# A change to a kernel

A Trainium2 kernel in Tile for eight cores. Each change is traced through the code before it is run; then its result is given, and at the end why.

## The inputs

From the reference program:

~~~python
kernel_name = 'mk_adaln_d1_jaxref_r8_d39bb7'
~~~

The reference program's inputs, by name, type and shape, before any split over the cores:

~~~text
L0_attn_x: bfloat16 [4, 1024, 128]
L0_attn_w_qkv: bfloat16 [384, 128]
L0_attn_w_proj: bfloat16 [128, 128]
L0_attn_b_proj: bfloat16 [128]
L0_ffn_g1: bfloat16 [128]
L0_ffn_g2: bfloat16 [128]
L0_ffn_wq: bfloat16 [128, 1024]
L0_ffn_wk: bfloat16 [128, 256]
L0_ffn_wv: bfloat16 [128, 256]
L0_ffn_wo: bfloat16 [1024, 128]
L0_ffn_router_w: bfloat16 [128, 8]
L0_ffn_router_b: bfloat16 [8]
L0_ffn_w1: bfloat16 [8, 128, 256]
L0_ffn_w2: bfloat16 [8, 128, 256]
L0_ffn_w3: bfloat16 [8, 256, 128]
L0_c: bfloat16 [4, 128]
L0_wmod: bfloat16 [128, 768]
~~~

## The kernel

This version passes the check below. Parts that the changes do not touch are left out, as marked.

~~~python
import numpy as np
import concourse.bass as bass
from concourse import mybir
from concourse.libnrt import (
    PhysicalAddress,
    get_dma_mask_from_physical,
    logical_to_physical_core_id,
)
DT = mybir.dt
F32, F32R, F16, BF16, U32 = DT.float32, DT.float32r, DT.float16, DT.bfloat16, DT.uint32
ACT = mybir.ActivationFunctionType
ALU = mybir.AluOpType
AX = mybir.AxisListType
ET = mybir.EngineType
CHIP = [list(range(8))]
SHIFT = 15.0
GROUPS = [[0], [1, 7], [2, 6], [3, 5], [4]]
def input_shard_spec():
    return {
        "L0_attn_x": (("core_a", "core_b"), None, None),
        "L0_c": (("core_a", "core_b"), None),
    }
def _tables():
    inv = 10000.0 ** (-np.arange(0, 64, 2, dtype=np.float32) / 64)
    d, j = np.meshgrid(np.arange(128), np.arange(4), indexing="ij")
    rope = np.zeros((2, 128, 4, 512), np.float32)
# ... lines 27 to 29 left out
        for slot in range(2):
# ... lines 31 to 39 left out
        for slot in range(2):
# ... lines 41 to 62 left out
    t32[:, 128:144] = np.tile(np.arange(8), 2)[None]
# ... lines 64 to 67 left out
def kernel(tc, ins, outs):
# ... lines 69 to 75 left out
    with ExitStack() as es:
        sb = es.enter_context(tc.tile_pool(name="sb", bufs=1))
        ps = es.enter_context(tc.tile_pool(name="ps", bufs=1, space=bass.MemoryType.PSUM))
        wk_pool = es.enter_context(tc.tile_pool(name="wk", bufs=2))
        def S(shape, dt, name, **kw):
            return sb.tile(shape, dt, name=name, **{"tag": name, **kw})
        def W(shape, dt, tag, bufs=2):
            return wk_pool.tile(shape, dt, name=tag, tag=tag, bufs=bufs)
        turn = [0]
        def P1(name, tag=None):
            if tag is None:
                turn[0] += 1
                tag = "op"[turn[0] % 2]
            return ps.tile([128, 512], F32, name=name, tag=tag, bufs=2)
        def P2(name):
            return ps.tile([128, 2, 512], F32, name=name, tag="S", bufs=2)
        V, G, A, T = nc.vector, nc.gpsimd, nc.scalar, nc.tensor
        mm = T.matmul
        PE_, AC_, DV_, PO_ = ET.PE, ET.Activation, ET.DVE, ET.Pool
        dma = nc.sync.dma_start
# ... lines 96 to 102 left out
        dma(out=cT[:], in_=ins["L0_c"][0:1, :].rearrange("o c -> c o"))
        wmod = S([128, 768], BF16, "wmod")
        dma(out=wmod[:], in_=ins["L0_wmod"][:, :])
        dma(out=t32[:], in_=t32_d[:, :])
        wqkv = S([128, 3, 128], BF16, "wqkv")
        dma(out=wqkv[:], in_=ins["L0_attn_w_qkv"][:, :].rearrange("(t h) e -> h t e", t=3))
        wp = S([128, 128], BF16, "wp")
        dma(out=wp[:], in_=ins["L0_attn_w_proj"][:, :])
        xw = x[0, :, :].rearrange("(d k j) e -> k d j e", k=2, j=4)
        xo16 = S([128, 4, 128], BF16, "xo16")
        dma(out=xo16[:], in_=xw[bass.ds(par, 1)].rearrange("o d j e -> d (o j) e"))
        rows16 = S([128, 2, 128], BF16, "rows16")
        dma(out=rows16[:, 0, :], in_=ins["L0_attn_b_proj"][:].rearrange("(o e) -> o e", o=1).to_broadcast([128, 128]))
        dma(out=rows16[:, 1, :], in_=ins["L0_ffn_g2"][:].rearrange("(o e) -> o e", o=1).to_broadcast([128, 128]))
        gc16 = S([128, 2], BF16, "gc16")
        dma(out=gc16[:, 0:1], in_=ins["L0_ffn_g1"][:].rearrange("(c o) -> c o", o=1))
        dma(out=gc16[:, 1:2], in_=ins["L0_ffn_g2"][:].rearrange("(c o) -> c o", o=1))
        wk = S([128, 256], BF16, "wk")
        dma(out=wk[:], in_=ins["L0_ffn_wk"][:, :])
        wq = S([128, 1024], BF16, "wq")
        dma(out=wq[:], in_=ins["L0_ffn_wq"][:, :])
        wv = S([128, 256], BF16, "wv")
        dma(out=wv[:], in_=ins["L0_ffn_wv"][:, :])
        rope = S([128, 4, 512], F32, "rope")
        dma(out=rope[:], in_=rope_d[:, :, :, :][bass.ds(par, 1)].rearrange("o q s u -> q (o s) u"))
        t16 = S([128, 1152], F16, "t16")
        dma(out=t16[:], in_=t16_d[:, :, :][bass.ds(pid, 1)].rearrange("o q u -> q (o u)"))
# ... lines 130 to 133 left out
        dma(out=wo[0:64, :, 0:128], in_=wov)
        dma(out=wo[64:127, :, 0:128], in_=wov[0:63])
        dma(out=wo[127:128, :, :], in_=rrow_d[:, :, :])
        rw16 = S([128, 8], BF16, "rw16")
        dma(out=rw16[:], in_=ins["L0_ffn_router_w"][:, :])
        rb16 = S([128, 8], BF16, "rb16")
        dma(out=rb16[:], in_=ins["L0_ffn_router_b"][:].rearrange("(o e) -> o e", o=1).to_broadcast([128, 8]))
        w1 = S([128, 8, 256], BF16, "w1")
        dma(out=w1[:], in_=ins["L0_ffn_w1"][:, :, :].rearrange("x c h -> c x h"))
        w2 = S([128, 8, 256], BF16, "w2")
        dma(out=w2[:], in_=ins["L0_ffn_w2"][:, :, :].rearrange("x c h -> c x h"))
        w3 = S([128, 8, 2, 128], BF16, "w3")
        dma(out=w3[:], in_=ins["L0_ffn_w3"][:, :, :].rearrange("x (b q) e -> q x b e", q=128))
        identf = t32[:, 0:128]
        iota0 = t32[:, 128:144]
        iota1 = t32[:, 144:160]
        identb = S([128, 128], BF16, "identb")
        ones16 = S([128, 128], F16, "ones16")
        onesb = S([128, 128], BF16, "onesb")
        mhalf = S([128, 8], F32, "mhalf")
        shiftb = S([128, 1], F32, "shiftb")
        id2 = S([128, 64], F16, "id2")
        wqs = S([128, 1024], BF16, "wqs")
        wks = S([128, 256], BF16, "wks")
        G.memset(mhalf[:], -0.5)
        G.memset(onesb[:], 1.0)
        G.memset(wo[0:127, :, 128:129], 0.0)
        warm = S([128, 1], F32, "warm")
        idle = S([128, 512], BF16, "idle")
        G.memset(idle[:], 0.0)
        def keep_warm(n, tag=None):
            p = P1("pidle", tag)
            for _ in range(n):
                mm(p[:], lhsT=idle[:, 0:128], rhs=idle[:], start=True, stop=True)
        V.memset(shiftb[:], -SHIFT)
        A.activation(warm[:], shiftb[:], ACT.Exp)
        V.memset(ones16[:], 1.0)
        def row(r):
            return r.rearrange("q (o e) -> q o e", o=1).to_broadcast([128, 4, 128])
        st1 = S([128, 8, 6], F32, "st1")
        mv1 = S([128, 8, 2], F32, "mv1")
        rs1 = S([128, 8], F32, "rs1")
        nb1 = S([128, 8], F32, "nb1")
        xn = S([128, 8, 128], F32, "xn")
        def ln_stats(a):
            for t in range(a, a + 4):
                V.bn_stats(st1[:, t, :], xb16[:, t, :])
                V.bn_aggr(mv1[:, t, :], st1[:, t, :])
        def ln_apply(a):
            for t in range(a, a + 4):
                if t % 4 == 3:
                    A.activation(xn[:, t, :], xb16[:, t, :], ACT.Identity, bias=nb1[:, t : t + 1], scale=rs1[:, t : t + 1])
                else:
                    V.tensor_scalar(xn[:, t, :], xb16[:, t, :], mv1[:, t, 0:1], rs1[:, t : t + 1], ALU.subtract, ALU.mult)
        cf = S([128, 1], F32, "cf")
        ce = S([128, 1], F32, "ce")
        A.activation(ce[:], cT[:], ACT.Exp, scale=-1.0)
        V.tensor_scalar(ce[:], ce[:], 1.0, None, ALU.add)
        V.reciprocal(ce[:], ce[:])
        V.tensor_tensor(cf[:], cT[:], ce[:], op=ALU.mult)
        sl = S([128, 2], BF16, "sl")
        V.tensor_copy(sl[:, 0:1], cf[:])
        V.tensor_tensor(sl[:, 1:2], cf[:], sl[:, 0:1], op=ALU.subtract)
        ln_stats(0)
        ln_stats(4)
        G.tensor_scalar(rs1[:], mv1[:, :, 1], 1e-5, None, ALU.add)
        G.tensor_tensor(rs1[:], rs1[:], mhalf[:], op=ALU.pow)
        pm = P1("pm")
        for i in range(6):
            mm(pm[:, 2 * i : 2 * i + 2], lhsT=wmod[:, 128 * i : 128 * i + 128], rhs=sl[:], start=True, stop=True)
        modT = S([128, 6], F32, "modT")
        V.tensor_reduce(modT[:], pm[:, 0:12].rearrange("c (i k) -> c i k", k=2), axis=AX.X, op=ALU.add)
        D1 = S([128, 1], F32, "D1")
        V.tensor_scalar(D1[:], modT[:, 1:2], 1.0, None, ALU.add)
        sa16 = S([128, 1], F16, "sa16")
        V.tensor_copy(sa16[:], modT[:, 0:1])
        G.tensor_copy(identb[:], identf)
# ... lines 211 to 217 left out
        pT = ps.tile([128, 2, 128], BF16, name="pT", tag="p", bufs=2)
# ... lines 219 to 222 left out
        wvT, wpT = wT[:, 0, :], wT[:, 1, :]
        pv = P1("pv")
        mm(pv[:, 0:1], lhsT=Ah[:], rhs=sa16[:], start=True, stop=True)
        mm(pv[:, 1:2], lhsT=wvT, rhs=sa16[:], start=True, stop=True)
        mm(pv[:, 128:256], lhsT=onesb[:], rhs=wpT, start=True, stop=True)
        avec = S([128, 2], F32, "avec")
        V.tensor_copy(avec[:], pv[:, 0:2])
        V.scalar_tensor_tensor(nb1[:], mv1[:, :, 0], -1.0, rs1[:], ALU.mult, ALU.mult)
        ln_apply(0)
        ln_apply(4)
        xTh = S([128, 1024], F16, "xTh")
        xTl = S([128, 1024], F16, "xTl")
        for hf in range(2):
            pt = P1("pxt")
            for t in range(4):
                T.transpose(pt[:, 128 * t : 128 * t + 128], xn[:, 4 * hf + t, :], identf)
# ... lines 239 to 282 left out
        for src, dst in ((wk, wks), (wq, wqs)):
# ... lines 284 to 292 left out
        G.tensor_tensor(g2gb[:], rows16[:, 1, :], gb, op=ALU.mult)
        G.tensor_scalar(g2gb[:], g2gb[:], float(np.sqrt(128.0)), None, ALU.mult)
        w3g = S([128, 8, 2, 128], F16, "w3g")
        G.tensor_tensor(w3g[:].rearrange("q x b e -> q (x b) e"), w3[:].rearrange("q x b e -> q (x b) e"), gb.rearrange("q (o e) -> q o e", o=1).to_broadcast([128, 16, 128]), op=ALU.mult)
        gathered = [S([128, 8, 256], BF16, f"gathered{half}") for half in range(2)]
        for g_ in gathered:
            G.memset(g_[:], 0.0)
        keep_warm(14)
        V1 = S([128, 8, 256], F32R, "V1")
        x1 = S([128, 4, 128], F32, "x1")
        eps_root = float(np.sqrt(128e-6))
        hhx = S([128, 4, 129], F32, "hhx")
        G.memset(hhx[:, :, 128:129], eps_root)
        hh = hhx[:, :, 0:128]
        tn = S([128, 4, 128], F32, "tn")
        tT = S([128, 2, 512], F16, "tT")
        tP = S([128, 2, 512], F16, "tP")
# ... lines 310 to 315 left out
        def values1(hf):
            pvv = P1("pvv", "o")
            for t in range(4):
                kb = 4 * hf + t
                for i, xt in enumerate((xTh, xTl)):
                    mm(pvv[:, 128 * t : 128 * t + 128], lhsT=xt[:, 128 * kb : 128 * kb + 128], rhs=wvT, start=(i == 0), stop=(i == 1))
            pvr = pvv[:].rearrange("q (t d) -> q t d", t=4)
            vs = V1[:, 4 * hf : 4 * hf + 4, :]
            A.copy(vs[:, :, 0:128], pvr)
            V.tensor_tensor(vs[:, :, 128:256], pvr, vs[:, :, 0:128].bitcast(F32), op=ALU.subtract)
        def scores1(j):
            qs = slice(128 * j, 128 * j + 128)
            sp = P2("s1")
            for hf in range(2):
                cs = slice(512 * hf, 512 * hf + 512)
                mm(sp[:, hf, :], lhsT=Qh[:, qs], rhs=xTh[:, cs], start=True, stop=False)
                mm(sp[:, hf, :], lhsT=Qh[:, qs], rhs=xTl[:, cs], start=False, stop=False)
                mm(sp[:, hf, :], lhsT=Ql[:, qs], rhs=xTh[:, cs], start=False, stop=True)
            V.tensor_reduce(mx[:, j : j + 1], sp[:], axis=AX.XY, op=ALU.max, negate=True)
            pe = W([128, 1024], F32, "pe1")
            A.activation(pe[:], sp[:].rearrange("q a b -> q (a b)"), ACT.Exp, bias=mx[:, j : j + 1], accum_out=rsum[:, j : j + 1])
            return pe
        def flip1(j, pe):
            PT = W([128, 8, 128], F32R, "PT1")
            for hf in range(2):
                pt = P1("ppt", "p")
                for t in range(4):
                    kb = 4 * hf + t
                    T.transpose(pt[:, 128 * t : 128 * t + 128], pe[:, 128 * kb : 128 * kb + 128], identf)
                dst = PT[:, 4 * hf : 4 * hf + 4, :]
                src = pt[:].rearrange("q (t k) -> q t k", t=4)
                if hf == 0:
                    A.copy(dst, src)
                else:
                    V.tensor_copy(dst, src)
            V.reciprocal(rsum[:, j : j + 1], rsum[:, j : j + 1])
            return PT
        def weigh1(j, PT):
            po = P1("po1", "o")
            for kb in range(8):
                mm(po[:, 0:256], lhsT=PT[:, kb, :], rhs=V1[:, kb, :], start=(kb == 0), stop=(kb == 7))
            ot = W([128, 128], F32, "ot1")
            on = W([128, 128], F32, "on1")
            A.activation(ot[:], po[:, 0:128], ACT.Copy, scale=rsum[:, j : j + 1])
            V.scalar_tensor_tensor(on[:], po[:, 128:256], rsum[:, j : j + 1], ot[:], ALU.mult, ALU.add)
            onh = W([128, 2, 128], F16, "onh1")
            A.copy(onh[:, 0, :], on[:])
            V.tensor_tensor(onh[:, 1, :], on[:], onh[:, 0, :], op=ALU.subtract)
            return onh
        def residual1(j, onh):
            p2 = P1("p2", "o")
            for i, (l, r) in enumerate(((0, 0), (0, 1), (1, 0))):
                mm(p2[:, 0:128], lhsT=onh[:, l, :], rhs=wpg[:, r, :], start=(i == 0), stop=(i == 2))
            c = slice(j, j + 1)
            V.tensor_tensor(x1[:, j, :], p2[:, 0:128], xbase[:, j, :], op=ALU.add)
            V.bn_stats(st2[:, j, :], x1[:, j, :])
            V.bn_aggr(mv2[:, j, :], st2[:, j, :])
            G.tensor_scalar(rs2[:, c], mv2[:, j, 1:2], 1e-5, None, ALU.add)
            G.tensor_tensor(rs2[:, c], rs2[:, c], mhalf[:, 0:1], op=ALU.pow)
            V.scalar_tensor_tensor(hh[:, j, :], x1[:, j, :], mv2[:, j, 0:1], cb1, ALU.subtract, ALU.mult)
        def norm2(j):
            c = slice(j, j + 1)
            V.scalar_tensor_tensor(hh[:, j, :], hh[:, j, :], rs2[:, c], sbr, ALU.mult, ALU.add)
            jk = W([128, 129], F32, "junk")
            A.activation(jk[:], hhx[:, j, :], ACT.Square, accum_out=ss2[:, c])
            G.tensor_tensor(ss2[:, c], ss2[:, c], mhalf[:, 0:1], op=ALU.pow)
        def turn2(j):
            V.tensor_scalar(tn[:, j, :], hh[:, j, :], ss2[:, j : j + 1], None, ALU.mult)
            pt = P1("ptt", "p")
            T.transpose(pt[:, 0:128], tn[:, j, :], identf)
            th = tT[:, 0, :].rearrange("c (d j) -> c j d", j=4)[:, j, :]
            tl = tT[:, 1, :].rearrange("c (d j) -> c j d", j=4)[:, j, :]
            A.activation(th, pt[:, 0:128], ACT.Copy, scale=g1c)
            V.scalar_tensor_tensor(tl, pt[:, 0:128], g1c, th, ALU.mult, ALU.subtract)
        with tc.manual_schedule(engines={PE_, AC_, DV_}):
            pes, PTs, onhs = {}, {}, {}
            for step in "S0 S1 V0 F0 V1 S2 F1 W0 S3 F2 W1 R0 F3 W2 R1 W3 N0 R2 N1 R3 I6 T0 N2 I4 T1 N3 I4 T2 I2 T3 I2".split():
                what, j = step[0], int(step[1])
                if what == "I":
                    keep_warm(j, "o")
                elif what == "S":
                    pes[j] = scores1(j)
                elif what == "V":
                    values1(j)
                elif what == "F":
                    PTs[j] = flip1(j, pes[j])
                elif what == "W":
                    onhs[j] = weigh1(j, PTs[j])
                elif what == "R":
                    residual1(j, onhs[j])
                elif what == "N":
                    norm2(j)
                else:
                    turn2(j)
        with tc.collective(replica_groups=CHIP, shared_outs=[tP[:]], sems=1, alternate_barrier_sems=True) as cc:
            for arm in tc.SwitchCoreId([ET.Pool], n=128):
                me = arm.pa.phys
                pa = PhysicalAddress.from_phys(me ^ 1)
                cc.remote_dma(tP[:], tT[:], remote_sem=cc.sems[0], pid=pa.pnc, routing_id=pa.rid, dma_engine_mask=get_dma_mask_from_physical(me, me ^ 1))
            cc.wait_inc(cc.sems[0], 16, acquire=[tP[:]])
        def rotary(p1, p2, slot, eng=None):
            c, s = rope[:, 2 * slot, :], rope[:, 2 * slot + 1, :]
            m1 = W([128, 512], F32, "m1", bufs=3)
            m2 = W([128, 512], F32, "m2")
            V.tensor_tensor(m1[:], p1[:], c, op=ALU.mult)
            V.tensor_tensor(m2[:], p2[:], s, op=ALU.mult)
            (eng or G).tensor_tensor(m1[:], m1[:], m2[:], op=ALU.add)
            return m1[:].rearrange("c (k u) -> c k u", u=64)
        def split(mv, hi, lo, eng=None):
            A.copy(hi, mv)
            (eng or G).tensor_tensor(lo, mv, hi, op=ALU.subtract)
        def proj(w, blk, t, tag):
            p = P1("pj", tag)
            for i in range(2):
                mm(p[:], lhsT=w[:, 128 * blk : 128 * blk + 128], rhs=t[:, i, :], start=(i == 0), stop=(i == 1))
            return p
        kh = S([128, 2, 8, 2, 64], F16, "kh")
        kl = S([128, 2, 8, 2, 64], F16, "kl")
        tB = S([128, 2, 8, 128], F16, "tB")
        def gather_t(slot, t, eng):
            for i in range(2):
                eng(tB[:, i, :, 64 * slot : 64 * slot + 64], t[:, i, :].rearrange("c (k u) -> c k u", u=64))
        def k_rot(m, slot, tag, eng):
            t = (tT, tP)[slot]
            return rotary(proj(wk, m, t, tag), proj(wks, m, t, tag), slot, eng)
        def k_split(mv, m, slot, eng=None):
            split(mv, kh[:, m, :, slot, :], kl[:, m, :, slot, :], eng)
        def attend_all(safe):
# ... lines 444 to 446 left out
            V.memset(va[:, :, :, 127:128].bitcast(F32), 1.0)
            def q_rot(blk, tag, eng):
                return rotary(proj(wq, blk, tT, tag), proj(wqs, blk, tT, tag), 0, eng)
            def q_split(mv, blk):
                split(mv, *(t[:, blk, :].rearrange("c (k u) -> c k u", u=64) for t in (qh, ql)))
            def values(kp, tag):
                p = P1("pvp", tag)
                for kk in range(2):
                    kb = 2 * kp + kk
                    for i in range(2):
                        mm(p[:, 256 * kk : 256 * kk + 256], lhsT=tB[:, i, kb, :], rhs=wv[:], start=(i == 0), stop=(i == 1))
                pr = p[:].rearrange("q (k h v) -> q k h v", k=2, h=4)
                dst = va[:, 2 * kp : 2 * kp + 2, :, :]
                A.copy(dst[:, :, :, 0:64], pr)
                V.tensor_tensor(dst[:, :, :, 64:127], pr[:, :, :, 0:63], dst[:, :, :, 0:63].bitcast(F32), op=ALU.subtract)
# ... lines 462 to 467 left out
            def row_max(blk):
                m = blk % 2
                D = S([128, 512], BF16, "Dmax")
# ... lines 471 to 487 left out
            def scores(blk, gi, D):
                m = blk % 2
                sp = P2("s2")
                parts, off = [], 0
                for kb in GROUPS[gi]:
                    parts.append((kb, off, 512 - 64 * kb))
                    off += 512 - 64 * kb
                for kb, o, n in parts:
                    qsl = slice(64 * kb, 512)
                    for ti, (kk, qq) in enumerate(terms):
                        for h, r in enumerate(halves):
                            mm(sp[:, h, o : o + n], lhsT=kk[r, m, kb, :, :].rearrange("c s u -> c (s u)"), rhs=qq[r, blk, qsl], start=(ti == 0), stop=False, skip_group_check=True)
                    if D is not None:
                        for h, r in enumerate(halves):
                            mm(sp[:, h, o : o + n], lhsT=ones16[r, :], rhs=D[r, qsl], start=False, stop=False, skip_group_check=True)
                    for h, r in enumerate(halves):
                        mm(sp[:, h, o : o + 64], lhsT=maskt[r, :], rhs=id2[r, :], start=False, stop=True, skip_group_check=True)
                pe = W([128, 2, 512], F32R, "pe2", bufs=3)
                if D is None:
                    A.activation(pe[:, :, 0:off], sp[:, :, 0:off], ACT.Exp, scale=0.125, bias=shiftb[:])
                else:
                    A.activation(pe[:, :, 0:off], sp[:, :, 0:off], ACT.Exp, scale=0.125)
                return parts, pe
            def weigh(blk, gi, parts, pe, oo):
                m = blk % 2
                for kb, o, n in parts:
                    for h in range(2):
                        mm(oo[h][:, 64 * kb : 512], lhsT=va[:, kb, 2 * m + h, :], rhs=pe[:, h, o : o + n], start=(kb == 0), stop=(gi == 4), skip_group_check=True)
            def evac(oo, last):
                res = [(W([128, 4, 128], BF16, "oh"), W([128, 4, 128], BF16, "ol")) for h in range(2)]
                srcs = [o[:].rearrange("c (d j) -> c j d", j=4) for o in oo]
                if last:
                    for h in range(2):
                        A.copy(res[h][0][:], srcs[h])
                    for h in range(2):
                        V.tensor_tensor(res[h][1][:], srcs[h], res[h][0][:], op=ALU.subtract)
                    return res
                fs = [W([128, 4, 128], F32, "of") for h in range(2)]
                V.tensor_copy(fs[0][:], srcs[0])
                A.copy(fs[1][:], srcs[1])
                for h in range(2):
                    V.tensor_copy(res[h][0][:], fs[h][:])
                    G.tensor_tensor(res[h][1][:], fs[h][:], res[h][0][:], op=ALU.subtract)
                return res
            def project(blk, h, pair, tag="p"):
                head = 2 * blk + h
                for jp in range(2):
                    py = P1("py", tag)
                    pyv = py[:, 0:258].rearrange("q (j e) -> q j e", j=2)
                    for jj in range(2):
                        for i, o_ in enumerate(pair):
                            mm(pyv[:, jj, :], lhsT=o_[:, 2 * jp + jj, :], rhs=wo[:, head, :], start=(i == 0), stop=(i == 1))
                    ri = rinv[:, head, 2 * jp : 2 * jp + 2]
                    V.reciprocal(ri, pyv[:, :, 128])
                    for jj in range(2):
                        j = 2 * jp + jj
                        base = hh if head == 0 else acc
                        V.scalar_tensor_tensor(acc[:, j, :], pyv[:, jj, 0:128], rinv[:, head, j : j + 1], base[:, j, :], ALU.mult, ALU.add)
# ... lines 546 to 548 left out
            with tc.manual_schedule(engines={PE_, AC_, DV_, PO_}):
                if not safe:
# ... lines 551 to 556 left out
                    k_split(k1, 0, 1, V)
                    gather_t(1, tP, V.tensor_copy)
                else:
                    q_split(q_rot(0, "p", V), 0)
                    Ds[0] = row_max(0)
                nxt = scores(0, 0, Ds.get(0))
                values(0, "p")
                values(3, "p")
                done, qv, kv = None, None, None
                for i, (n, blk, gi) in enumerate(items):
                    cur = nxt
                    if i + 1 < len(items):
                        n2, b2, g2 = items[i + 1]
                        if safe and g2 == 0:
                            Ds[b2] = row_max(b2)
                        nxt = scores(b2, g2, Ds.get(b2))
                    if gi == 0:
                        oo = (P1("oA", "o"), P1("oB", "o"))
                    if n == 0 and gi < 2:
                        values(1 + gi, "p")
                    weigh(blk, gi, *cur, oo)
                    if gi == 0:
                        if kv is not None:
                            k_split(*kv)
                            kv = None
                        if n < 7:
                            qv = q_rot(order[n + 1], "p", G)
                    if gi in (1, 2) and n > 0:
                        project(order[n - 1], gi - 1, done[gi - 1])
                    if gi == 2 and n < 7:
                        q_split(qv, order[n + 1])
                    if gi == 3 and n in (1, 2) and not safe:
                        kv = (k_rot(1, n - 1, "p", G), 1, n - 1)
                    if gi == 4:
                        done = evac(oo, n == 7)
                for h in range(2):
                    project(7, h, done[h], "po"[h])
            return accx, rinv
        ov = out[:, :, :].rearrange("b (d k h j) e -> h k d b (j e)", k=2, h=2, j=2)
        def moe(accx, rinv):
            acc = accx[:, :, 0:128]
            four = [128, 4, 2, 8]
            def over8(a):
                return a.rearrange("q j (k o) -> q j k o", o=1).to_broadcast(four)
            def over4(a):
                return a.rearrange("q (o k x) -> q o k x", o=1, k=2).to_broadcast(four)
            def flat(a):
                return a[:].rearrange("q j k x -> q j (k x)")
            yT = S([128, 512], F32, "yT")
            yT16 = S([128, 512], F16, "yT16")
            msq = S([128, 4], F32, "msq")
            rstd = S([128, 4], F32, "rstd")
            lg = S([128, 4, 8], F32, "lg")
            mx8 = S([128, 4, 8], F32, "mx8")
# ... lines 611 to 619 left out
            sc = S([128, 4, 2], F32, "sc")
            base = S([128, 4, 128], F32, "base")
            ag = S([128, 4, 128], F32, "ag")
            cum = S([128, 4, 16], F32, "cum")
            val = S([128, 4, 16], F32, "val")
            best = S([128, 4, 1], F32, "best")
            ohr = S([128, 4, 8], F16, "ohr")
            kept = S([128, 4, 16], F32, "kept")
            wy = S([128, 4], F32, "wy")
            wx = S([128, 4], F32, "wx")
            mk = S([128, 8, 512], F16, "mk", tag="b2")
            xm = S([128, 8, 512], F16, "xm", tag="b3")
            gm = S([128, 2, 8, 512], F16, "gm", tag="b1")
            fo = [S([128, 2, 128], BF16, f"fo{half}") for half in range(2)]
            G.memset(cnt[:], 0.0)
            with tc.manual_schedule(engines={PE_, AC_, DV_, PO_}):
# ... lines 636 to 646 left out
                V.scalar_tensor_tensor(okr[:], rflat, 1e28, okr[:], ALU.is_le, ALU.mult)
                V.tensor_reduce(oks[:], okr[:], axis=AX.X, op=ALU.add)
                V.tensor_scalar(cnt[:, 16:17], oks[:], 63.5, None, ALU.is_lt)
                pl = P1("pl", "o")
                for j in range(4):
                    mm(pl[:, 8 * j : 8 * j + 8], lhsT=yT[:, 128 * j : 128 * j + 128], rhs=rwf[:], start=True, stop=True)
                keep_warm(12)
                V.tensor_tensor(lg[:], pl[:, 0:32].rearrange("q (j x) -> q j x", j=4), r4.to_broadcast([128, 4, 8]), op=ALU.mult)
                V.tensor_tensor(lg[:], lg[:], rbf[:].rearrange("q (o x) -> q o x", o=1).to_broadcast([128, 4, 8]), op=ALU.add)
                for j in range(4):
                    V.max(mx8[:, j, :], lg[:, j, :])
                for j in range(4):
                    V.max_index(ix8[:, j, :], mx8[:, j, :], lg[:, j, :])
                V.tensor_tensor(oh[:], over4(iota0), over8(ix8[:, :, 0:2]), op=ALU.is_equal)
                with nc.allow_low_precision(reason="counts of at most four are exact"):
                    V.tensor_reduce(cnt[:, 0:16], oh[:].rearrange("q j k x -> q (k x) j"), axis=AX.X, op=ALU.add)
                V.tensor_tensor(sc[:, :, 0], mx8[:, :, 1], mx8[:, :, 0], op=ALU.subtract)
                A.activation(sc[:, :, 1], sc[:, :, 0], ACT.Exp)
                A.activation(warm[:], sc[:, 0, 0:1], ACT.Gelu)
                A.copy(yT16[:], yT[:])
                V.tensor_tensor(ohv[:], oh[:], over4(iota1), op=ALU.mult)
                V.tensor_copy(ohc[:, 0], oh[:, 0])
                V.tensor_scalar(sc[:, :, 0], sc[:, :, 1], 1.0, None, ALU.add)
                V.tensor_tensor(ohc[:, 1], ohc[:, 0], oh[:, 1], op=ALU.add)
                V.reciprocal(sc[:, :, 0], sc[:, :, 0])
                V.tensor_tensor(ohc[:, 2], ohc[:, 1], oh[:, 2], op=ALU.add)
                V.tensor_tensor(sc[:, :, 1], sc[:, :, 1], sc[:, :, 0], op=ALU.mult)
                V.tensor_tensor(ohc[:, 3], ohc[:, 2], oh[:, 3], op=ALU.add)
                V.tensor_tensor(ohs[:], oh[:], over8(sc[:]), op=ALU.mult)
                V.tensor_tensor(ohc[:, :, 1, :], ohc[:, :, 1, :], ohc[:, :, 0, :], op=ALU.add)
# ... lines 677 to 680 left out
            G.tensor_tensor(base[:], base[:], x1[:], op=ALU.add)
            G.tensor_tensor(ag[:], acc, row(g2gb[:]), op=ALU.mult)
            with tc.manual_schedule(engines={PE_, AC_, DV_}):
                pc = P1("pc", "p")
                for r in range(8):
                    cr = count[:, 128 * r : 128 * r + 128]
                    mm(pc[:, 0:16], lhsT=cr, rhs=call[:, r, 0:16], start=(r == 0), stop=False, skip_group_check=True)
                    mm(pc[:, 8:16], lhsT=cr, rhs=call[:, r, 0:8], start=False, stop=(r == 7), skip_group_check=True)
                keep_warm(6)
                mm(pc[:, 16:24], lhsT=onesb[:], rhs=call[:, :, 16], start=True, stop=True, skip_group_check=True)
                V.tensor_tensor(cum[:], flat(ohc), pc[:, 0:16].rearrange("q (o x) -> q o x", o=1).to_broadcast([128, 4, 16]), op=ALU.add)
                V.scalar_tensor_tensor(val[:], cum[:], 512.0, flat(ohv), ALU.is_lt, ALU.mult)
                V.tensor_reduce(best[:], val[:], axis=AX.X, op=ALU.max)
                for j in range(4):
                    V.tensor_scalar(ohr[:, j, :], iota1[:, 0:8], best[:, j, :], rstd[:, j : j + 1], ALU.is_equal, ALU.mult)
                badf = S([128, 1], F32, "badf")
                badi = S([128, 1], DT.int32, "badi")
                pab = [P2("pab") for _ in range(2)]
                def spread(e):
                    p = P1("pmk")
                    for j in range(4):
                        mm(p[:, 128 * j : 128 * j + 128], lhsT=ohr[:, j, e : e + 1].to_broadcast([128, 128]), rhs=identb[:], start=True, stop=True)
                    A.copy(mk[:, e, :], p[:])
                    V.tensor_tensor(xm[:, e, :], mk[:, e, :], yT16[:], op=ALU.mult)
                def hidden(hb, e):
                    for k, w in enumerate((w1, w2)):
                        mm(pab[hb][:, k, :], lhsT=w[:, e, 128 * hb : 128 * hb + 128], rhs=xm[:, e, :], start=(e == 0), stop=(e == 7))
                def gelu(hb, half):
                    cs = slice(256 * half, 256 * half + 256)
                    a1 = W([128, 256], F32, "a1", bufs=4)
                    gel = W([128, 256], F16, "gel", bufs=4)
                    A.copy(a1[:], pab[hb][:, 0, cs])
                    V.tensor_tensor(a1[:], a1[:], pab[hb][:, 1, cs], op=ALU.mult)
                    A.activation(gel[:], a1[:], ACT.Gelu)
                    return gel
                def select(hb, half, gel):
                    cs = slice(256 * half, 256 * half + 256)
                    for e in range(0, 8, 4):
                        V.tensor_tensor(gm[:, hb, e : e + 4, cs], mk[:, e : e + 4, cs], gel[:].rearrange("q (o t) -> q o t", o=1).to_broadcast([128, 4, 256]), op=ALU.mult)
                def output(hb, j):
                    for e in range(8):
                        mm(py[j][:, 0:128], lhsT=gm[:, hb, e, 128 * j : 128 * j + 128], rhs=w3g[:, e, hb, :], start=(hb == 0 and e == 0), stop=(hb == 1 and e == 7))
                spread(0)
                spread(1)
                for e in range(8):
                    if e + 2 < 8:
                        spread(e + 2)
                    hidden(0, e)
                V.scalar_tensor_tensor(kept[:], cum[:], 512.0, flat(ohs), ALU.is_lt, ALU.mult)
                V.tensor_reduce(badf[:], pc[:, 16:24], axis=AX.X, op=ALU.add)
                V.tensor_reduce(wy[:], kept[:], axis=AX.X, op=ALU.add)
                V.tensor_copy(badi[:], badf[:])
                for e in range(8):
                    hidden(1, e)
                gels = [gelu(0, half) for half in range(2)]
                V.tensor_scalar(wx[:], wy[:], -1.0, 1.0, ALU.mult, ALU.add)
                V.tensor_tensor(wy[:], wy[:], rstd[:], op=ALU.mult)
                for half in range(2):
                    select(0, half, gels[half])
                V.tensor_tensor(wx[:], wx[:], rstd[:], op=ALU.mult)
                V.tensor_tensor(wy[:], wy[:], msq[:], op=ALU.mult)
                for j in range(4):
                    V.scalar_tensor_tensor(base[:, j, :], ag[:, j, :], wx[:, j : j + 1], base[:, j, :], ALU.mult, ALU.add)
                py = [P1("py3") for _ in range(4)]
                for j in range(4):
                    output(0, j)
                gels = [gelu(1, half) for half in range(2)]
                for half in range(2):
                    select(1, half, gels[half])
                    for j in (2 * half, 2 * half + 1):
                        output(1, j)
                for half in range(2):
                    for jj in range(2):
                        j = 2 * half + jj
                        V.scalar_tensor_tensor(fo[half][:, jj, :], py[j][:, 0:128], wy[:, j : j + 1], base[:, j, :], ALU.mult, ALU.add)
            with tc.collective(replica_groups=CHIP, shared_outs=[g_[:] for g_ in gathered], sems=2, alternate_barrier_sems=True) as cc:
                for arm in tc.SwitchCoreId([ET.Pool], n=256):
                    lg_ = arm.logical
# ... lines 759 to 766 left out
                    if r == 0:
                        for half in range(2):
                            cc.wait_inc(cc.sems[half], 64, acquire=[gathered[half][:]])
            for half in range(2):
                for k in range(2):
# ... lines 772 to 778 left out
~~~

## The check

Each version is built for the chip and then run in the instruction-level simulator with its race detector on. The run must end, and the outputs must be finite and agree with the reference within bounds. A version can fail by a data race, a semaphore race, a deadlock, NaN or inf, wrong values, a read of memory that it has not written, or a refusal by the build. The simulator fills memory that was never written with NaN and refuses most reads of bytes that still belong to an earlier tile. Tile gives a tile its slot at its first write; tiles of one tag take their slots in the order in which the code first writes them, while other ready work may be reordered; a deadlock over slots is found when the kernel is built.

## Change 1, to the kernel above

~~~diff
--- before.py
+++ after.py
@@ -151,14 +151,18 @@
         ones16 = S([128, 128], F16, "ones16")
         onesb = S([128, 128], BF16, "onesb")
         mhalf = S([128, 8], F32, "mhalf")
+        warm = S([128, 1], F32, "warm")
+        warmp = S([128, 1], F32, "warmp")
+        onep = S([128, 1], F32, "onep")
+        V.memset(onep[:], 1.0)
         shiftb = S([128, 1], F32, "shiftb")
         id2 = S([128, 64], F16, "id2")
         wqs = S([128, 1024], BF16, "wqs")
         wks = S([128, 256], BF16, "wks")
         G.memset(mhalf[:], -0.5)
+        G.tensor_tensor(warmp[:], onep[:], mhalf[:, 0:1], op=ALU.pow)
         G.memset(onesb[:], 1.0)
         G.memset(wo[0:127, :, 128:129], 0.0)
-        warm = S([128, 1], F32, "warm")
         idle = S([128, 512], BF16, "idle")
         G.memset(idle[:], 0.0)
         def keep_warm(n, tag=None):
@@ -179,7 +183,10 @@
             for t in range(a, a + 4):
                 V.bn_stats(st1[:, t, :], xb16[:, t, :])
                 V.bn_aggr(mv1[:, t, :], st1[:, t, :])
+            G.tensor_scalar(rs1[:, a : a + 4], mv1[:, a : a + 4, 1], 1e-5, None, ALU.add)
+            G.tensor_tensor(rs1[:, a : a + 4], rs1[:, a : a + 4], mhalf[:, 0:4], op=ALU.pow)
         def ln_apply(a):
+            V.scalar_tensor_tensor(nb1[:, a : a + 4], mv1[:, a : a + 4, 0], -1.0, rs1[:, a : a + 4], ALU.mult, ALU.mult)
             for t in range(a, a + 4):
                 if t % 4 == 3:
                     A.activation(xn[:, t, :], xb16[:, t, :], ACT.Identity, bias=nb1[:, t : t + 1], scale=rs1[:, t : t + 1])
@@ -196,8 +203,6 @@
         V.tensor_tensor(sl[:, 1:2], cf[:], sl[:, 0:1], op=ALU.subtract)
         ln_stats(0)
         ln_stats(4)
-        G.tensor_scalar(rs1[:], mv1[:, :, 1], 1e-5, None, ALU.add)
-        G.tensor_tensor(rs1[:], rs1[:], mhalf[:], op=ALU.pow)
         pm = P1("pm")
         for i in range(6):
             mm(pm[:, 2 * i : 2 * i + 2], lhsT=wmod[:, 128 * i : 128 * i + 128], rhs=sl[:], start=True, stop=True)
@@ -227,7 +232,6 @@
         mm(pv[:, 128:256], lhsT=onesb[:], rhs=wpT, start=True, stop=True)
         avec = S([128, 2], F32, "avec")
         V.tensor_copy(avec[:], pv[:, 0:2])
-        V.scalar_tensor_tensor(nb1[:], mv1[:, :, 0], -1.0, rs1[:], ALU.mult, ALU.mult)
         ln_apply(0)
         ln_apply(4)
         xTh = S([128, 1024], F16, "xTh")
@@ -295,8 +299,6 @@
         w3g = S([128, 8, 2, 128], F16, "w3g")
         G.tensor_tensor(w3g[:].rearrange("q x b e -> q (x b) e"), w3[:].rearrange("q x b e -> q (x b) e"), gb.rearrange("q (o e) -> q o e", o=1).to_broadcast([128, 16, 128]), op=ALU.mult)
         gathered = [S([128, 8, 256], BF16, f"gathered{half}") for half in range(2)]
-        for g_ in gathered:
-            G.memset(g_[:], 0.0)
         keep_warm(14)
         V1 = S([128, 8, 256], F32R, "V1")
         x1 = S([128, 4, 128], F32, "x1")
@@ -332,11 +334,11 @@
                 mm(sp[:, hf, :], lhsT=Qh[:, qs], rhs=xTl[:, cs], start=False, stop=False)
                 mm(sp[:, hf, :], lhsT=Ql[:, qs], rhs=xTh[:, cs], start=False, stop=True)
             V.tensor_reduce(mx[:, j : j + 1], sp[:], axis=AX.XY, op=ALU.max, negate=True)
-            pe = W([128, 1024], F32, "pe1")
+            pe = W([128, 1024], F32, "big", bufs=4)
             A.activation(pe[:], sp[:].rearrange("q a b -> q (a b)"), ACT.Exp, bias=mx[:, j : j + 1], accum_out=rsum[:, j : j + 1])
             return pe
         def flip1(j, pe):
-            PT = W([128, 8, 128], F32R, "PT1")
+            PT = W([128, 8, 128], F32R, "big", bufs=4)
             for hf in range(2):
                 pt = P1("ppt", "p")
                 for t in range(4):
@@ -384,12 +386,14 @@
             pt = P1("ptt", "p")
             T.transpose(pt[:, 0:128], tn[:, j, :], identf)
             th = tT[:, 0, :].rearrange("c (d j) -> c j d", j=4)[:, j, :]
-            tl = tT[:, 1, :].rearrange("c (d j) -> c j d", j=4)[:, j, :]
             A.activation(th, pt[:, 0:128], ACT.Copy, scale=g1c)
+            return pt
+        def low2(j, pt):
+            th, tl = (tT[:, i, :].rearrange("c (d j) -> c j d", j=4)[:, j, :] for i in range(2))
             V.scalar_tensor_tensor(tl, pt[:, 0:128], g1c, th, ALU.mult, ALU.subtract)
         with tc.manual_schedule(engines={PE_, AC_, DV_}):
-            pes, PTs, onhs = {}, {}, {}
-            for step in "S0 S1 V0 F0 V1 S2 F1 W0 S3 F2 W1 R0 F3 W2 R1 W3 N0 R2 N1 R3 I6 T0 N2 I4 T1 N3 I4 T2 I2 T3 I2".split():
+            pes, PTs, onhs, pts = {}, {}, {}, {}
+            for step in "S0 S1 V0 F0 V1 S2 F1 W0 S3 F2 W1 R0 F3 W2 R1 W3 N0 R2 N1 R3 I2 T0 L0 T1 N2 L1 I3 N3 T2 L2 I3 T3 L3".split():
                 what, j = step[0], int(step[1])
                 if what == "I":
                     keep_warm(j, "o")
@@ -405,8 +409,10 @@
                     residual1(j, onhs[j])
                 elif what == "N":
                     norm2(j)
+                elif what == "T":
+                    pts[j] = turn2(j)
                 else:
-                    turn2(j)
+                    low2(j, pts[j])
         with tc.collective(replica_groups=CHIP, shared_outs=[tP[:]], sems=1, alternate_barrier_sems=True) as cc:
             for arm in tc.SwitchCoreId([ET.Pool], n=128):
                 me = arm.pa.phys
@@ -421,6 +427,22 @@
             V.tensor_tensor(m2[:], p2[:], s, op=ALU.mult)
             (eng or G).tensor_tensor(m1[:], m1[:], m2[:], op=ALU.add)
             return m1[:].rearrange("c (k u) -> c k u", u=64)
+        def raw_begin(w, blk, t, tag):
+            p = proj(w, blk, t, tag)
+            raw = W([128, 512], F32, "raw", bufs=4)
+            swp = W([128, 512], F32, "swp")
+            A.copy(raw[:], p[:])
+            for h in range(2):
+                for k in range(2):
+                    a, b = 64 * h + 32 * k, 64 * h + 32 * (1 - k)
+                    dma(out=swp[a : a + 32, :], in_=raw[b : b + 32, :])
+            return raw, swp
+        def raw_cos(rs, slot):
+            V.tensor_tensor(rs[0][:], rs[0][:], rope[:, 2 * slot, :], op=ALU.mult)
+        def raw_sin(rs, slot):
+            V.tensor_tensor(rs[1][:], rs[1][:], rope[:, 2 * slot + 1, :], op=ALU.mult)
+            G.tensor_tensor(rs[0][:], rs[0][:], rs[1][:], op=ALU.add)
+            return rs[0][:].rearrange("c (k u) -> c k u", u=64)
         def split(mv, hi, lo, eng=None):
             A.copy(hi, mv)
             (eng or G).tensor_tensor(lo, mv, hi, op=ALU.subtract)
@@ -502,7 +524,7 @@
                             mm(sp[:, h, o : o + n], lhsT=ones16[r, :], rhs=D[r, qsl], start=False, stop=False, skip_group_check=True)
                     for h, r in enumerate(halves):
                         mm(sp[:, h, o : o + 64], lhsT=maskt[r, :], rhs=id2[r, :], start=False, stop=True, skip_group_check=True)
-                pe = W([128, 2, 512], F32R, "pe2", bufs=3)
+                pe = W([128, 2, 512], F32R, "big", bufs=4)
                 if D is None:
                     A.activation(pe[:, :, 0:off], sp[:, :, 0:off], ACT.Exp, scale=0.125, bias=shiftb[:])
                 else:
@@ -562,7 +584,17 @@
                 nxt = scores(0, 0, Ds.get(0))
                 values(0, "p")
                 values(3, "p")
-                done, qv, kv = None, None, None
+                todo = {n: [(wq, order[n + 2], tT, 0, (qh, ql))] for n in range(6)}
+                if not safe:
+                    for n, slot in ((1, 0), (2, 1)):
+                        todo[n].append((wk, 1, (tT, tP)[slot], slot, None))
+                done, q1, work, ready = None, None, [], []
+                def finish(item, mv):
+                    w, blk_, t, slot, dst = item
+                    if dst is None:
+                        k_split(mv, blk_, slot)
+                    else:
+                        q_split(mv, blk_)
                 for i, (n, blk, gi) in enumerate(items):
                     cur = nxt
                     if i + 1 < len(items):
@@ -572,23 +604,34 @@
                         nxt = scores(b2, g2, Ds.get(b2))
                     if gi == 0:
                         oo = (P1("oA", "o"), P1("oB", "o"))
-                    if n == 0 and gi < 2:
-                        values(1 + gi, "p")
+                        if n == 0:
+                            values(1, "p")
+                            q1 = q_rot(order[1], "p", G)
+                        else:
+                            jobs = todo.get(n, [])
+                            work = [(it, raw_begin(it[0], it[1], it[2], "p")) for it in jobs]
+                    if n == 0 and gi == 1:
+                        values(2, "p")
+                        work = [(it, raw_begin(it[0], it[1], it[2], "p")) for it in todo[0]]
                     weigh(blk, gi, *cur, oo)
-                    if gi == 0:
-                        if kv is not None:
-                            k_split(*kv)
-                            kv = None
-                        if n < 7:
-                            qv = q_rot(order[n + 1], "p", G)
                     if gi in (1, 2) and n > 0:
                         project(order[n - 1], gi - 1, done[gi - 1])
-                    if gi == 2 and n < 7:
-                        q_split(qv, order[n + 1])
-                    if gi == 3 and n in (1, 2) and not safe:
-                        kv = (k_rot(1, n - 1, "p", G), 1, n - 1)
+                    if gi == 1:
+                        for it, mv in ready:
+                            finish(it, mv)
+                        ready = []
+                    if gi == 2:
+                        if n == 0:
+                            q_split(q1, order[1])
+                        for it, rs in work:
+                            raw_cos(rs, it[3])
                     if gi == 4:
                         done = evac(oo, n == 7)
+                        ready = [(it, raw_sin(rs, it[3])) for it, rs in work]
+                        work = []
+                    if n == 7 and gi == 0 and not safe:
+                        for g_ in gathered:
+                            G.memset(g_[:], 0.0)
                 for h in range(2):
                     project(7, h, done[h], "po"[h])
             return accx, rinv
@@ -602,6 +645,11 @@
                 return a.rearrange("q (o k x) -> q o k x", o=1, k=2).to_broadcast(four)
             def flat(a):
                 return a[:].rearrange("q j k x -> q j (k x)")
+            def over_channels(col):
+                p = P1("pover", "p")
+                for j in range(4):
+                    mm(p[:, 128 * j : 128 * j + 128], lhsT=col(j).to_broadcast([128, 128]), rhs=identb[:], start=True, stop=True)
+                return p
             yT = S([128, 512], F32, "yT")
             yT16 = S([128, 512], F16, "yT16")
             msq = S([128, 4], F32, "msq")
@@ -622,8 +670,10 @@
             ag = S([128, 4, 128], F32, "ag")
             cum = S([128, 4, 16], F32, "cum")
             val = S([128, 4, 16], F32, "val")
-            best = S([128, 4, 1], F32, "best")
-            ohr = S([128, 4, 8], F16, "ohr")
+            best = S([128, 4, 1], F16, "best")
+            rst16 = S([128, 4], F16, "rst16")
+            yR = S([128, 512], F16, "yR")
+            B = S([128, 512], F16, "B")
             kept = S([128, 4, 16], F32, "kept")
             wy = S([128, 4], F32, "wy")
             wx = S([128, 4], F32, "wx")
@@ -650,7 +700,7 @@
                 pl = P1("pl", "o")
                 for j in range(4):
                     mm(pl[:, 8 * j : 8 * j + 8], lhsT=yT[:, 128 * j : 128 * j + 128], rhs=rwf[:], start=True, stop=True)
-                keep_warm(12)
+                keep_warm(3, "o")
                 V.tensor_tensor(lg[:], pl[:, 0:32].rearrange("q (j x) -> q j x", j=4), r4.to_broadcast([128, 4, 8]), op=ALU.mult)
                 V.tensor_tensor(lg[:], lg[:], rbf[:].rearrange("q (o x) -> q o x", o=1).to_broadcast([128, 4, 8]), op=ALU.add)
                 for j in range(4):
@@ -663,7 +713,11 @@
                 V.tensor_tensor(sc[:, :, 0], mx8[:, :, 1], mx8[:, :, 0], op=ALU.subtract)
                 A.activation(sc[:, :, 1], sc[:, :, 0], ACT.Exp)
                 A.activation(warm[:], sc[:, 0, 0:1], ACT.Gelu)
+                A.copy(rst16[:], rstd[:])
+                pR = over_channels(lambda j: rst16[:, j : j + 1])
                 A.copy(yT16[:], yT[:])
+                V.tensor_tensor(yR[:], yT16[:], pR[:], op=ALU.mult)
+                keep_warm(8, "o")
                 V.tensor_tensor(ohv[:], oh[:], over4(iota1), op=ALU.mult)
                 V.tensor_copy(ohc[:, 0], oh[:, 0])
                 V.tensor_scalar(sc[:, :, 0], sc[:, :, 1], 1.0, None, ALU.add)
@@ -686,69 +740,76 @@
                     cr = count[:, 128 * r : 128 * r + 128]
                     mm(pc[:, 0:16], lhsT=cr, rhs=call[:, r, 0:16], start=(r == 0), stop=False, skip_group_check=True)
                     mm(pc[:, 8:16], lhsT=cr, rhs=call[:, r, 0:8], start=False, stop=(r == 7), skip_group_check=True)
-                keep_warm(6)
                 mm(pc[:, 16:24], lhsT=onesb[:], rhs=call[:, :, 16], start=True, stop=True, skip_group_check=True)
+                keep_warm(5, "o")
                 V.tensor_tensor(cum[:], flat(ohc), pc[:, 0:16].rearrange("q (o x) -> q o x", o=1).to_broadcast([128, 4, 16]), op=ALU.add)
                 V.scalar_tensor_tensor(val[:], cum[:], 512.0, flat(ohv), ALU.is_lt, ALU.mult)
-                V.tensor_reduce(best[:], val[:], axis=AX.X, op=ALU.max)
-                for j in range(4):
-                    V.tensor_scalar(ohr[:, j, :], iota1[:, 0:8], best[:, j, :], rstd[:, j : j + 1], ALU.is_equal, ALU.mult)
+                with nc.allow_low_precision(reason="expert numbers are exact"):
+                    V.tensor_reduce(best[:], val[:], axis=AX.X, op=ALU.max)
+                pB = over_channels(lambda j: best[:, j, :])
+                A.copy(B[:], pB[:])
                 badf = S([128, 1], F32, "badf")
                 badi = S([128, 1], DT.int32, "badi")
                 pab = [P2("pab") for _ in range(2)]
                 def spread(e):
-                    p = P1("pmk")
-                    for j in range(4):
-                        mm(p[:, 128 * j : 128 * j + 128], lhsT=ohr[:, j, e : e + 1].to_broadcast([128, 128]), rhs=identb[:], start=True, stop=True)
-                    A.copy(mk[:, e, :], p[:])
-                    V.tensor_tensor(xm[:, e, :], mk[:, e, :], yT16[:], op=ALU.mult)
-                def hidden(hb, e):
+                    V.tensor_scalar(mk[:, e, :], B[:], float(e + 1), None, ALU.is_equal)
+                    V.tensor_tensor(xm[:, e, :], mk[:, e, :], yR[:], op=ALU.mult)
+                def hidden(hb, e, cs):
                     for k, w in enumerate((w1, w2)):
-                        mm(pab[hb][:, k, :], lhsT=w[:, e, 128 * hb : 128 * hb + 128], rhs=xm[:, e, :], start=(e == 0), stop=(e == 7))
-                def gelu(hb, half):
+                        mm(pab[hb][:, k, cs], lhsT=w[:, e, 128 * hb : 128 * hb + 128], rhs=xm[:, e, cs], start=(e == 0), stop=(e == 7), skip_group_check=True)
+                def gelu_in(hb, half):
                     cs = slice(256 * half, 256 * half + 256)
                     a1 = W([128, 256], F32, "a1", bufs=4)
-                    gel = W([128, 256], F16, "gel", bufs=4)
                     A.copy(a1[:], pab[hb][:, 0, cs])
                     V.tensor_tensor(a1[:], a1[:], pab[hb][:, 1, cs], op=ALU.mult)
+                    return a1
+                def gelu_out(a1):
+                    gel = W([128, 256], F16, "gel", bufs=4)
                     A.activation(gel[:], a1[:], ACT.Gelu)
                     return gel
                 def select(hb, half, gel):
                     cs = slice(256 * half, 256 * half + 256)
                     for e in range(0, 8, 4):
                         V.tensor_tensor(gm[:, hb, e : e + 4, cs], mk[:, e : e + 4, cs], gel[:].rearrange("q (o t) -> q o t", o=1).to_broadcast([128, 4, 256]), op=ALU.mult)
-                def output(hb, j):
-                    for e in range(8):
+                def output(hb, j, es):
+                    for e in es:
                         mm(py[j][:, 0:128], lhsT=gm[:, hb, e, 128 * j : 128 * j + 128], rhs=w3g[:, e, hb, :], start=(hb == 0 and e == 0), stop=(hb == 1 and e == 7))
-                spread(0)
-                spread(1)
+                lo4, hi4 = range(4), range(4, 8)
                 for e in range(8):
-                    if e + 2 < 8:
-                        spread(e + 2)
-                    hidden(0, e)
+                    spread(e)
+                    hidden(0, e, slice(0, 512))
                 V.scalar_tensor_tensor(kept[:], cum[:], 512.0, flat(ohs), ALU.is_lt, ALU.mult)
                 V.tensor_reduce(badf[:], pc[:, 16:24], axis=AX.X, op=ALU.add)
                 V.tensor_reduce(wy[:], kept[:], axis=AX.X, op=ALU.add)
                 V.tensor_copy(badi[:], badf[:])
+                a1s = [gelu_in(0, half) for half in range(2)]
+                V.tensor_scalar(wx[:], wy[:], -1.0, 1.0, ALU.mult, ALU.add)
                 for e in range(8):
-                    hidden(1, e)
-                gels = [gelu(0, half) for half in range(2)]
-                V.tensor_scalar(wx[:], wy[:], -1.0, 1.0, ALU.mult, ALU.add)
-                V.tensor_tensor(wy[:], wy[:], rstd[:], op=ALU.mult)
-                for half in range(2):
-                    select(0, half, gels[half])
+                    hidden(1, e, slice(0, 256))
+                for e in range(8):
+                    hidden(1, e, slice(256, 512))
+                gels = [gelu_out(a1) for a1 in a1s]
                 V.tensor_tensor(wx[:], wx[:], rstd[:], op=ALU.mult)
-                V.tensor_tensor(wy[:], wy[:], msq[:], op=ALU.mult)
-                for j in range(4):
-                    V.scalar_tensor_tensor(base[:, j, :], ag[:, j, :], wx[:, j : j + 1], base[:, j, :], ALU.mult, ALU.add)
+                select(0, 0, gels[0])
+                select(0, 1, gels[1])
                 py = [P1("py3") for _ in range(4)]
                 for j in range(4):
-                    output(0, j)
-                gels = [gelu(1, half) for half in range(2)]
-                for half in range(2):
-                    select(1, half, gels[half])
-                    for j in (2 * half, 2 * half + 1):
-                        output(1, j)
+                    output(0, j, range(8))
+                for j in range(2):
+                    V.scalar_tensor_tensor(base[:, j, :], ag[:, j, :], wx[:, j : j + 1], base[:, j, :], ALU.mult, ALU.add)
+                g10 = gelu_out(gelu_in(1, 0))
+                select(1, 0, g10)
+                for es in (lo4, hi4):
+                    for j in (0, 1):
+                        output(1, j, es)
+                a11 = gelu_in(1, 1)
+                g11 = gelu_out(a11)
+                for j in range(2, 4):
+                    V.scalar_tensor_tensor(base[:, j, :], ag[:, j, :], wx[:, j : j + 1], base[:, j, :], ALU.mult, ALU.add)
+                select(1, 1, g11)
+                for es in (lo4, hi4):
+                    for j in (2, 3):
+                        output(1, j, es)
                 for half in range(2):
                     for jj in range(2):
                         j = 2 * half + jj
~~~

### Trace

1. The hunks, in order.
 - `warm` moves up. New `warmp` and `onep` [128,1], with a V memset and a G `pow`.
 - `rs1` and `nb1` are computed per half inside `ln_stats` and `ln_apply`.
 - The `gathered` memsets move to n = 7, gi = 0 of `attend_all`, only when `not safe`.
 - `pe1`, `PT1` and `pe2` share SBUF tag `big`, 4 slots.
 - `turn2` is split into T and L steps, with a new step string.
 - `raw_begin`, `raw_cos`, `raw_sin`: one projection, tags `raw` (4) and `swp` (2), four DMAs that swap 32-partition blocks.
 - The attention loop gets `todo`, `work`, `ready`, `finish`.
 - `moe`: `over_channels` on PSUM tag `p`, `best` F16, `rst16`, `yR`, `B`. `spread` uses compares, `hidden` takes columns, the gelu is split, and two `wy` products go.

2. LayerNorm. Does any tile half lack a writer before its read? `ln_stats(0)` writes `mv1[:,0:4]`, then G writes `rs1[:,0:4]`; `ln_stats(4)` writes 4:8. `ln_apply(a)` writes `nb1[:, a:a+4]` before the ScalarE read at t = a+3. `mhalf` is memset before the first `pow`, and `onep` before `warmp`. The Trainium skill's GPSIMD page warns that consecutive Pool instructions are no barrier between the cores. Here each partition reads only its own partition's value, so no other core's bytes are involved.

3. `big`, 4 slots, first attention. S0 and S1 take pe0 and pe1; F0 takes PT0 and ends pe0. S2 adds pe2, so pe1, PT0, pe2 live. F1 adds PT1: four live, then pe1 ends; W0 ends PT0. S3 leaves pe2, PT1, pe3; F2 makes four, then pe2 ends; W1 ends PT1. F3 holds pe3, PT2, PT3. The count never passes 4, and each release precedes the next need in code order. In the second attention only `cur` and `nxt` live. All three shapes are 4096 bytes. No cycle.

4. Steps "T0 L0 T1 N2 L1 I3 N3 T2 L2 I3 T3 L3". T1 needs N1, already run; T2 follows N2, T3 follows N3. Each L reads `pts[j]` and `th` after its T, and at most one `pt` is outstanding at a new T. All `tT` columns are written before the collective. This closes.

5. Raw rotary, lives of tiles. At n = 0, gi = 1 one `raw` is made; n = 1 makes two, n = 2 makes two, n = 3 to 5 one each. Results are finished at gi = 1 of the next n.
 - Peak for `raw`: at n = 2, gi = 0 the two of n = 1 and two new ones make 4. The one of n = 0 ended at n = 1, gi = 1, earlier in ScalarE and Pool order.
 - `swp` ends with `raw_sin` at gi = 4, before the next gi = 0: two slots suffice.

6. Does `raw_cos` overwrite `raw` while the swap DMAs still read it? It is an in-place write on a tracked tile; Tile generates the wait of VectorE on the DMA reads. `raw_sin` reads `swp` after all four writes: (h,k) gives destinations 0, 32, 64, 96 from 32, 0, 96, 64, covering 128 partitions. These DMAs are SBUF to SBUF with equal dtypes, on SP. Legal.

7. Is the swapped projection the same as `proj(wqs)`? A swap of weight columns is a swap of output partitions. Whether `wqs` also carries a sign is in the lines left out; that, and `_tables`, cannot be settled. The 32-row blocks suit 32 frequencies per 64-channel head.

8. Are queries and keys ready? `q_split(q1, order[1])` comes at n = 0, gi = 2; `scores` for n = 1 are issued at n = 0, gi = 4. For n = 0, `order[2]` is finished at n = 1, gi = 1 and scored at n = 1, gi = 4. Last: n = 5 begins `order[7]`, finished at n = 6, gi = 1, scored at n = 6, gi = 4. Key block 1, slots 0 and 1, is finished at n = 2 and n = 3, gi = 1. The removed schedule split slot 1 at n = 3, gi = 0, after that trip's scores, so its odd blocks could start no earlier than the scores issued at gi = 1 of n = 3, which in this loop are for gi = 2 of the same block; a new block is first scored at n = 3, gi = 4. That follows gi = 1.

9. Values: group 1 reads kb 1 and 7, from `values(0)` and `values(3)`. Group 2 reads 2 and 6; `values(1)` at gi = 0 gives 2 and 3. Group 3 reads 3 and 5; `values(2)` at gi = 1 gives 4 and 5. All precede their `weigh`.

10. `gathered`: is it unwritten when `safe` runs? `badi` is produced by `moe`, so a safe repeat can only follow a fast pass, whose memset has run. The calls are left out. As `shared_outs`, its local memset precedes the collective in the code. This holds on the printed lines.

11. `moe` factors. Before, `mk` held rstd, so `gm` had one rstd, and `wy` took rstd·msq; with rstd = msq^-1/2 the product is 1. Now `mk` is 0 or 1 and `wy` is bare: also 1. Input `xm` had rstd·yT16; now `yR` has it. `wx` keeps its rstd. Consistent, given that rstd, whose writer is left out.

12. `spread` compares `B` with `float(e + 1)`, where `iota1[:, 0:8]` stood. The contents of `iota1` are left out; `best` = 0 must mean dropped, which fits 1 to 8. `B[c, 128j+t]` sums `best[k,j]` times identity, giving `best[t,j]`, exact in F16; `allow_low_precision` surrounds the reduction. `yR` has one PSUM input, legal by the skill's PSUM page.

13. `hidden(1, e, 0:256)` for 8 trips, then 256:512 with `start` at e = 0. The Trainium skill's PSUM page says the clear covers bits of the whole bank, not data. The first half is finished, so nothing is lost. `gelu_in(1,0)` reads the bank PE writes; Tile serializes same-bank pairs of two engines.

14. PSUM slots. Tag `p`: `pc` and `pB` fill two. Four untagged `py3` take two `o` and two `p` whatever the parity. `pB` ends with the copy to `B`; `pc` ends with the `badf` reduction, ahead on VectorE. `output(0, j)` follows. `pR` is read by `yR` before `pc` is needed. No cycle. `gm` columns for j = 0, 1 come from half 0; j = 2, 3 from half 1, selected first.

15. Space: three fewer 4096-byte slots, 12288 bytes freed; `raw` and `swp` add 6 × 2048 = 12288. `yR` and `B` add 2048, plus small columns. The total cannot be formed.

16. Weighing: no fault found on the printed lines. The riskiest new access is the in-place `raw_cos` beside the swap DMAs, closed by Tile's dependency tracking and the 4 and 2 slots of step 5. The remainder is the left-out rope sign and the small growth in space. The forecast is a pass.

Verdict before the run: it passes the check (chance of passing: 79 in 100).

### Result

The version passed the check.

## Why change 1 passed

A near version deadlocked:

~~~text
concourse.bass_interp.DeadlockException: Deadlock detected!
Tile raw_1012 (needed by I-1014, InstTensorCopy from kernel.py::434) is waiting for a slot of tag 'raw' (without tag= or offset=, a tile's tag is its name) of pool 'wk' (bufs=2); all of that tag's slots are held by raw_1002, raw_899.
If the tiles on a line above must be live at the same time, raise bufs= for their tag or give some of them another tag.
Core 0, ins I-1015, InstDMACopy from kernel.py::438 deadlocked waiting for instruction I-1014, InstTensorCopy from kernel.py::434 to complete in instruction I-1015
[cut]
~~~

From that version to this one:

~~~diff
--- before.py
+++ after.py
@@ -430,5 +430,5 @@
         def raw_begin(w, blk, t, tag):
             p = proj(w, blk, t, tag)
-            raw = W([128, 512], F32, "raw")
+            raw = W([128, 512], F32, "raw", bufs=4)
             swp = W([128, 512], F32, "swp")
             A.copy(raw[:], p[:])
~~~

The likeliest break was slots of tag `raw`. A `raw` tile lives from the `A.copy(raw[:], p[:])` in `raw_begin` until `finish`, one value of n later at gi = 1, because `raw_sin` returns a view of it. New ones are taken earlier, at gi = 0.

At n = 1, gi = 0 the tile made at n = 0 is still in `ready`, and two jobs start: three live. At n = 2, gi = 0 the two of n = 1 meet two new ones: four. From n = 3 the counts are three, then two. `bufs=4` equals the peak. `swp` ends with `raw_sin` at gi = 4, so two slots suffice.

The near version had the default two. Its message says `raw_1012`, needed by the copy I-1014, waits while `raw_1002` and `raw_899` hold both slots. Likely these are the second and first tiles of n = 1 and the tile of n = 0. `raw_899` is freed only by `finish`, whose `A.copy(hi, mv)` follows I-1014 on ScalarE, an engine in `manual_schedule`. The swap DMA I-1015 then waits on I-1014.

The rule, from the message and the code: slots must cover all tiles that are live before the next release in engine order.

On a chip. No chip run of this version is shown, and a pass in the simulator leaves that open.

The trace in hindsight. The forecast was right. Step 5 decided it: it counts four `raw` tiles at n = 2, gi = 0 and finds the release at gi = 1 after the need at gi = 0. It skips the three at n = 1, gi = 0, where the near version most likely stopped.

Step 8's account of odd key blocks rests on `order`, which is left out. Steps 7, 10, 11 and 12 rest on left-out `wqs` and `rope` contents, the calls of `attend_all`, the writer of `rstd` and `iota1`. The pass settles, for the checked run, the sign doubt of step 7 and the space doubt of step 15. It does not show that a safe repeat was executed.

To carry over. When a software pipeline keeps a tile across a loop trip, count live tiles where new ones are first written, including those whose release comes later on the same in-order engine, and compare the peak with `bufs`.
